# A change to a kernel

A Trainium2 kernel in raw Bass. Each change is traced through the code before it is run; then its result is given, and at the end why.

## The inputs

The reference program's inputs, by name, type and shape:

~~~text
L0_attn_x: float32 [4, 1024, 128]
L0_attn_qkv_w: float32 [128, 16, 192]
L0_attn_qkv_b: float32 [16, 192]
L0_attn_out_w: float32 [16, 64, 128]
L0_attn_out_b: float32 [128]
L0_ffn_w_gate: int32 [384, 128]
L0_ffn_w_up: int32 [384, 128]
L0_ffn_w_down: int32 [128, 384]
L1_attn_ln_w: float32 [128]
L1_attn_ln_b: float32 [128]
L1_attn_w_slow: float32 [128, 3088]
L1_attn_w_out: float32 [1024, 128]
L1_ffn_Wg: float32 [128, 8]
L1_ffn_W1: float32 [8, 128, 256]
L1_ffn_b1: float32 [8, 256]
L1_ffn_W2: float32 [8, 256, 128]
L1_ffn_b2: float32 [8, 128]
~~~

## The kernel

This version passes the check below. Parts that the changes do not touch are left out, as marked.

~~~python
from contextlib import ExitStack
import concourse.bass as bass
from concourse import mybir
F32 = mybir.dt.float32
F32R = mybir.dt.float32r
BF16 = mybir.dt.bfloat16
I32 = mybir.dt.int32
ALU = mybir.AluOpType
ACT = mybir.ActivationFunctionType
AX = mybir.AxisListType
P = 128
E = 128
B, S = 4, 1024
ROWS = S // P
H, D = 16, 64
PAIRS = H // 2
HID = 384
NHID = HID // P
X, XH, NXB = 8, 256, 2
TOP = 2
QG = 2
GB = ROWS // QG
# ... lines 23 to 27 left out
CREDIT = 1
SCORES = 2 * ROWS
FLIPS = GB + 2 * GB
def flips_before(qb):
    return qb if qb < GB else GB + 2 * (qb - GB)
def block_kernel(nc, x, qkv_w, qkv_b, out_w, out_b, w_gate, w_up, w_down, ln_w, ln_b, w_slow, w_out,
                 Wg, W1, b1, W2, b2, out):
    top = ExitStack()
    with top:
        def sem(name):
            return top.enter_context(nc.semaphore(name))
# ... lines 39 to 42 left out
        pair = [psum("pair0", [P, 1024]), psum("pair1", [P, 1024])]
# ... lines 44 to 46 left out
        x1 = sbuf("x1", [P, B, ROWS, E])
        ident = sbuf("ident", [P, P])
        columns = sbuf("columns", [P, COLUMNS])
        minus_half = sbuf("minus_half", [P, ROWS])
        eps = sbuf("eps", [P, ROWS])
        slow_sb = sbuf("slow_sb", [P, 3, H * D])
        beta_w = sbuf("beta_w", [P, H])
        wout_sb = sbuf("wout_sb", [P, PAIRS, E])
# ... lines 55 to 57 left out
        kept = pair, flip, accum, misc, x1, ident, columns, minus_half, eps
        late = slow_sb, beta_w, wout_sb, wg_sb, b2_sb, late_loaded
# ... lines 60 to 62 left out
def layer0(nc, sem, sbuf, kept, x, qkv_w, qkv_b, out_w, out_b, w_gate, w_up, w_down, ln_w, ln_b, w_slow, w_out, Wg, b1, b2, late):
    pair, flip, accum, misc, x1, ident, columns, minus_half, eps = kept
    slow_sb, beta_w, wout_sb, wg_sb, b2_sb, late_loaded = late
    bq8, bk = columns[:, 0:H], columns[:, H:2 * H]
    ctx = ExitStack()
    with ctx:
        def sb(name, shape, dt=F32):
            return sbuf(name, shape, dt, ctx)
# ... lines 71 to 75 left out
        outw_sb = sb("outw_sb", [P, PAIRS, E])
# ... lines 77 to 79 left out
        xn_all = sb("xn_all", [P, B, ROWS, E])
        xn = sb("xn", [P, ROWS, E])
        xnT = sb("xnT", [P, S])
        stats = sb("stats", [P, ROWS, 6])
        mv = sb("mv", [P, ROWS, 2])
        rstd = sb("rstd", [P, ROWS])
# ... lines 86 to 90 left out
        v_sb = sb("v_sb", [P, ROWS, 2 * D])
# ... lines 92 to 97 left out
        probs_T = sb("probs_T", [P, 2, ROWS, 512])
        att_T = sb("att_T", [P, PAIRS, S])
# ... lines 100 to 135 left out
        with nc.Block() as block:
            @block.sync
            def _(sp):
# ... lines 139 to 153 left out
                with sp.Fori(0, B) as b:
                    with sp.Fori(0, PAIRS) as n:
                        sp.wait_ge(v_made, b * PAIRS + n + CREDIT)
# ... lines 157 to 161 left out
            def _(pool):
# ... lines 163 to 186 left out
                pool.dma_start(wout_sb[:], w_out.rearrange("(n p) e -> p n e", p=P)).then_inc(late_loaded, 16)
                pool.dma_start(wg_sb[:], Wg).then_inc(late_loaded, 16)
                pool.dma_start(b2_sb[:], b2).then_inc(late_loaded, 16)
                with pool.Fori(0, B) as b:
# ... lines 191 to 193 left out
                    pool.tensor_tensor(xn[:], xn_all[:, bass.ds(b, 1), :, :].rearrange("p a r e -> p (a r) e"),
                                       zero[:].unsqueeze(1).broadcast_to([P, ROWS, E]), ALU.add).then_inc(xn_placed, 1)
                    pool.wait_ge(small_loaded, 32)
                    pool.tensor_tensor(x1[:, bass.ds(b, 1), :, :].rearrange("p a r e -> p (a r) e"),
                                       x1[:, bass.ds(b, 1), :, :].rearrange("p a r e -> p (a r) e"),
                                       outb_bc[:].unsqueeze(1).broadcast_to([P, ROWS, E]), ALU.add).then_inc(xob_ready, 1)
                    with pool.Fori(0, PAIRS) as n:
                        pool.wait_ge(pair_loaded, 80 * (b * PAIRS + n + 1))
# ... lines 202 to 205 left out
            def _(act):
# ... lines 207 to 209 left out
                def keep_part(it, n, h, c):
# ... lines 211 to 213 left out
                    act.activation((q_st, k_hi)[c][h][:], pair[h][:], ACT.Identity, bias=bias[:, bass.ds(2 * n + h, 1)]
                                   ).then_inc(hi_kept, 1)
                def softmax(it, qb, h):
                    i = 2 * qb + h
                    act.wait_ge(max_ready, it * SCORES + i + 1)
                    act.activation(probs[:, h, qb % 2, 0:P * (qb + 1)], pair[h][:, columns_of(qb)], ACT.Exp,
                                   bias=neg_max[:, i:i + 1], accum_out=row_sum[:, i:i + 1]).then_inc(probs_ready, 1)
                def keep_flip(it, qb, h):
# ... lines 222 to 225 left out
                    act.activation(probs_T[:, h, key0 + lo:key0 + qb + 1, at:at + P],
                                   flip[1][:, 0:P * (qb + 1 - lo)].rearrange("p (k q) -> p k q", q=P),
                                   ACT.Copy).then_inc(flip1_kept, 1)
                def keep_recip(it, g):
                    act.wait_ge(recip_flipped, it * QG + g + 1 + CREDIT)
                    act.wait_ge(att_kept, it * QG + g + CREDIT)
                    act.activation(recip_T[:], misc[:], ACT.Copy).then_inc(recipT_kept, 1)
# ... lines 233 to 236 left out
                def unit(it, n, more):
# ... lines 238 to 250 left out
                    for qb in range(5, ROWS - 1):
# ... lines 252 to 254 left out
                    for h in range(2):
                        if more:
                            keep_part(it + 1, n + 1, h, 0)
                        keep_flip(it, ROWS - 1, h)
# ... lines 259 to 264 left out
                with act.Fori(0, B) as b:
                    act.wait_ge(xn_flipped1, b + 1 + CREDIT)
                    act.activation(xnT[:, 512:1024], flip[1][:], ACT.Copy).then_inc(xnT_act, 1)
                    for c in range(2):
                        for h in range(2):
                            keep_part(b * PAIRS, 0, h, c)
                    for j in range(NHID):
                        act.wait_ge(gate_ready, b * NHID + j + 1)
                        act.wait_ge(hid_kept, b * NHID + j + CREDIT)
                        act.activation(act_gate[:], pair[0][:], ACT.Silu).then_inc(silu_ready, 1)
                    begin(b * PAIRS)
                    with act.Fori(0, PAIRS - 1) as n:
                        unit(b * PAIRS + n, n, True)
                    unit(b * PAIRS + PAIRS - 1, PAIRS - 1, False)
            @block.vector
            def _(dve):
# ... lines 281 to 286 left out
                with dve.Fori(0, B) as b:
                    dve.wait_ge(x_loaded, 16 * B)
                    rows = [x1[:, bass.ds(b, 1), r, :].rearrange("p a e -> p (a e)") for r in range(ROWS)]
                    for r in range(ROWS):
# ... lines 291 to 294 left out
                    for r in range(ROWS):
# ... lines 296 to 298 left out
                    for r in range(ROWS):
# ... lines 300 to 305 left out
                dve.tensor_copy(gate_T[:], pair[0][:, 0:HID]).then_inc(setup_copied, 1)
                dve.tensor_copy(up_T[:], pair[0][:, HID:2 * HID]).then_inc(setup_copied, 1)
                dve.tensor_copy(down_T[:], pair[1][:, 0:HID]).then_inc(setup_copied, 1)
                dve.tensor_copy(columns[:], pair[1][:, 512:512 + COLUMNS]).then_inc(setup_copied, 1)
# ... lines 310 to 313 left out
                def keep_rest(it, n, h, c):
# ... lines 315 to 317 left out
                    dve.scalar_tensor_tensor((q_st, k_lo)[c][h][rows, :], pair[h][rows, :], bias[rows, bass.ds(2 * n + h, 1)],
                                             (q_st, k_hi)[c][h][rows, :].bitcast(F32), ALU.add, ALU.subtract
                                             ).then_inc(lo_kept, 1)
                def maximum(it, qb, h):
                    i = 2 * qb + h
                    dve.wait_ge(scores_ready, it * SCORES + i + 1)
                    dve.tensor_reduce(out=neg_max[:, i:i + 1], in_=pair[h][:, columns_of(qb)], axis=AX.X,
# ... lines 325 to 352 left out
                def unit(it, n, more):
# ... lines 354 to 367 left out
                    for qb in range(5, ROWS - 1):
# ... lines 369 to 371 left out
                    for h in range(2):
                        if more:
                            keep_rest(it + 1, n + 1, h, 0)
                        keep_flip(it, ROWS - 1, h)
# ... lines 376 to 382 left out
                with dve.Fori(0, B) as b:
                    dve.wait_ge(xn_flipped0, b + 1)
                    dve.tensor_copy(xnT[:, 0:512], flip[0][:]).then_inc(xnT_dve, 1)
                    for c in range(2):
                        for h in range(2):
                            keep_rest(b * PAIRS, 0, h, c)
                    for j in range(NHID):
                        dve.wait_ge(silu_ready, b * NHID + j + 1)
                        dve.wait_ge(up_ready, b * NHID + j + 1)
                        dve.tensor_tensor(hid_T[:, j, :], pair[1][:], act_gate[:], ALU.mult).then_inc(hid_kept, 1)
                    begin(b * PAIRS, 0)
                    with dve.Fori(0, PAIRS - 1) as n:
                        unit(b * PAIRS + n, n, True)
                    unit(b * PAIRS + PAIRS - 1, PAIRS - 1, False)
# ... lines 397 to 402 left out
            def _(pe):
# ... lines 404 to 409 left out
                for w in range(2):
                    for j in range(NHID):
                        pe.transpose(pair[0][:, w * HID + j * P:w * HID + (j + 1) * P], raw_f[:, w, j * P:(j + 1) * P], ident[:])
                for j in range(NHID):
                    pe.transpose(pair[1][:, j * P:(j + 1) * P], raw_f[:, 2, j * P:(j + 1) * P], ident[:])
                pe.transpose(pair[1][:, 512:512 + COLUMNS], stage[:], ident[0:COLUMNS, 0:COLUMNS]).then_inc(setup_flipped, 1)
                pe.wait_ge(mask_made, 2)
                pe.wait_ge(setup_copied, 4)
                def project(it, h, c):
                    if c:
                        pe.wait_ge(lo_kept, 4 * it + h + 1)
                    for half in range(2):
                        last = pe.matmul(pair[h][:, 512 * half:512 * (half + 1)],
# ... lines 423 to 425 left out
                def project_values(it):
                    for r in range(ROWS):
# ... lines 428 to 430 left out
                def score(it, qb, h):
# ... lines 432 to 439 left out
                    for lo in range(0, L, 512):
                        w = max(2 * P, min(512, L - lo))
                        for k, part in enumerate((k_hi, k_lo)):
                            pe.matmul(pair[h][:, at + lo:at + lo + w], lhsT=q_st[h][:, P * qb:P * (qb + 1)],
                                      rhs=part[h][:, lo:lo + w], start=k == 0, stop=k == 1 and lo + 512 < L)
                    pe.matmul(pair[h][:, at + L - P:at + L], lhsT=ident_bf[:], rhs=mask[:], start=False, stop=True
                              ).then_inc(scores_ready, 1)
                def flip_probs(it, qb, h):
# ... lines 448 to 450 left out
                    for f, before, lo, hi in todo:
                        pe.wait_ge((flip0_kept, flip1_kept)[f], before)
# ... lines 453 to 463 left out
                def weigh(it, g):
                    done = it * FLIPS + flips_before(GB * (g + 1)) + CREDIT
                    pe.wait_ge(flip0_kept, done)
                    pe.wait_ge(flip1_kept, done)
# ... lines 468 to 480 left out
                def unit(it, more):
# ... lines 482 to 498 left out
                    for qb in range(5, ROWS - 1):
# ... lines 500 to 504 left out
                    for h in range(2):
                        if more:
                            pe.wait_ge(probs_ready, it * SCORES + 2 * (ROWS - 1) + h + 1 + CREDIT)
                            project(it + 1, h, 0)
                        flip_probs(it, ROWS - 1, h)
# ... lines 510 to 517 left out
                with pe.Fori(0, B) as b:
                    pe.wait_ge(xn_placed, b + 1)
                    pe.wait_ge(x1_kept, 2 * b + CREDIT)
                    for r in range(ROWS):
# ... lines 522 to 527 left out
                    pe.wait_ge(q_scaled, b * PAIRS + 1)
                    for c in range(2):
                        for h in range(2):
                            project(b * PAIRS, h, c)
                    for j in range(NHID):
                        for h, w_T in enumerate((gate_T, up_T)):
                            if j == 0:
                                pe.wait_ge(lo_kept, 4 * PAIRS * b + 2 + h + 1)
# ... lines 536 to 539 left out
                            for half in range(2):
                                last = pe.matmul(pair[h][:, 512 * half:512 * (half + 1)], lhsT=w_T[:, P * j:P * (j + 1)],
# ... lines 542 to 545 left out
                    begin(b * PAIRS)
                    with pe.Fori(0, PAIRS - 1) as n:
                        unit(b * PAIRS + n, True)
                    unit(b * PAIRS + PAIRS - 1, False)
                    pe.wait_ge(outw_loaded, 16)
                    pe.wait_ge(att_kept, (b + 1) * PAIRS * QG + CREDIT)
                    for r in range(ROWS):
                        dst = flip[r // GB][:, P * (r % GB):P * (r % GB + 1)]
                        for n2 in range(PAIRS):
                            pe.matmul(dst, lhsT=att_T[:, n2, P * r:P * (r + 1)], rhs=outw_sb[:, n2, :], start=n2 == 0, stop=False)
                        for j in range(NHID):
                            last = pe.matmul(dst, lhsT=hid_T[:, j, P * r:P * (r + 1)], rhs=down_T[:, P * j:P * (j + 1)],
# ... lines 558 to 560 left out
def layer1(nc, sem, sbuf, kept, W1, W2, late, out):
    pair, flip, accum, misc, x1, ident, columns, minus_half, eps = kept
    slow_sb, beta_w, wout_sb, wg_sb, b2_sb, late_loaded = late
    b1_col, lnw_col, lnb_col = columns[:, 2 * H:2 * H + X * NXB], columns[:, COLUMNS - 2:COLUMNS - 1], columns[:, COLUMNS - 1:COLUMNS]
    HD = H * D
    PARTS = 3 * B
    XS = X // B
    PRODS = 2 * B - 1
    SUMS = B - 1
    STEPS = SUMS * (SUMS + 1) // 2 - SUMS
    HALVES = 2 * B
    ctx = ExitStack()
    with ctx:
        def sb(name, shape, dt=F32):
            return sbuf(name, shape, dt, ctx)
        w1_sb = sb("w1_sb", [P, X, XH])
        w2_sb = sb("w2_sb", [P, X, NXB, E])
        experts_loaded = sem("experts_loaded")
        stats1 = sb("stats1", [P, B, 6])
        mv_n, mv_h = sb("mv_n", [P, B, 2]), sb("mv_h", [P, B, 2])
        rstd_n, rstd_h = sb("rstd_n", [P, B]), sb("rstd_h", [P, B])
        nrm = sb("nrm", [P, B, E])
        hat = sb("hat", [P, B, E])
        nrm_T = sb("nrm_T", [P, B * P])
        h_T = sb("h_T", [P, B * P])
        small = sb("small", [P, B * (H + X)])
        sig = sb("sig", [P, 2, B * H])
        beta = sb("beta", [P, B, H])
        gate = sb("gate", [P, B, X])
        stat4 = sb("stat4", [P, 4, B])
        above = sb("above", [P, B, X, X])
        equal = sb("equal", [P, B, X, X])
        earlier = sb("earlier", [P, X, X])
        rank = sb("rank", [P, B, X])
        score = sb("score", [P, B, X])
        score_T = sb("score_T", [X, B * P])
        e_buf = sb("e_buf", [P, 2, HD])
# ... lines 598 to 603 stand in the diff
        kk = sb("kk", [P, B, H])
        qk = sb("qk", [P, B, H])
        U = sb("U", [P, B, B, H])
        tmp = sb("tmp", [P, B, B, H])
        M = sb("M", [P, B, H])
        terms = [sb("terms0", [P, B - 1, HD]), sb("terms1", [P, B, HD])]
        outs_T = sb("outs_T", [P, 2, PAIRS, P])
        hid = sb("hid", [P, 2, NXB, B * P])
        earlier_step, earlier_made = sem("earlier_step"), sem("earlier_made")
        u_cleared, norm_step, gate_step, row_step = sem("u_cleared"), sem("norm_step"), sem("gate_step"), sem("row_step")
        inv_step, varn_step = sem("inv_step"), sem("varn_step")
        varn_ready, rstdn_ready, varh_ready, rstdh_ready = sem("varn_ready"), sem("rstdn_ready"), sem("varh_ready"), sem("rstdh_ready")
        nrm_ready, hat_ready, resid_ready = sem("nrm_ready"), sem("hat_ready"), sem("resid_ready")
        nrm_flipped, hat_flipped, nrmT_kept, hT_kept = sem("nrm_flipped"), sem("hat_flipped"), sem("nrmT_kept"), sem("hT_kept")
        small_made, small_kept, beta_low, beta_exp = sem("small_made"), sem("small_kept"), sem("beta_low"), sem("beta_exp")
# ... lines 619 to 625 stand in the diff
        terms_ready, sum_step, sum_ready = sem("terms_ready"), sem("sum_step"), sem("sum_ready")
        out_flipped, outT_kept = sem("out_flipped"), sem("outT_kept")
        attn_ready, fin_ready, stored = sem("attn_ready"), sem("fin_ready"), sem("stored")
        out_v = out.rearrange("s (t p) e -> t p s e", p=P)
        def heads(ap):
            return ap.rearrange("p (h d) -> p h d", h=H)
        def rows_of(t):
            return x1[:, :, bass.ds(t, 1), :].rearrange("p s a e -> p s (a e)")
        def row_of(t, s):
            return x1[:, s, bass.ds(t, 1), :].rearrange("p a e -> p (a e)")
        def tiles(engine, body):
            body(0, True, False)
            with engine.Fori(1, ROWS - 1) as t:
                body(t, False, False)
            body(ROWS - 1, False, True)
        with nc.Block() as block:
            @block.sync
            def _(sp):
                sp.dma_start(w1_sb[:], W1.rearrange("x e h -> e x h")).then_inc(experts_loaded, 16)
                sp.dma_start(w2_sb[:], W2.rearrange("x (j p) e -> p x j e", p=P)).then_inc(experts_loaded, 16)
                with sp.Fori(0, ROWS) as t:
                    sp.wait_ge(fin_ready, t + 1)
                    sp.dma_start(out_v[t], rows_of(t)).then_inc(stored, 16)
                sp.wait_ge(stored, 16 * ROWS)
            @block.gpsimd
            def _(pool):
                pool.memset(earlier[:], 1.0).then_inc(earlier_step, 1)
                pool.wait_ge(earlier_step, 1)
                pool.affine_select(out=earlier[:], in_=earlier[:], compare_op=ALU.is_gt, fill=0.0, base=0,
                                   pattern=[[1, X], [-1, X]], channel_multiplier=0).then_inc(earlier_made, 1)
                def deviation(t, mv, rstd, ready, step, done):
                    pool.wait_ge(ready, t + 1)
                    pool.tensor_tensor(rstd[:], mv[:, :, 1], eps[:, 0:B], ALU.add).then_inc(varn_step, 1)
                    pool.wait_ge(varn_step, 2 * t + step)
                    pool.tensor_tensor(rstd[:], rstd[:], minus_half[:, 0:B], ALU.pow).then_inc(done, 1)
# ... lines 661 to 668 left out
                def products(t, s, first):
                    dst = prod[s % 2]
                    pool.wait_ge(qk_kept, 2 * (B * t + s + 1))
                    if s >= 2 or not first:
                        pool.wait_ge(prod_used, B * t + s - 1)
                    if s:
                        pool.tensor_tensor(dst[:, 0:s, :], ks[:, 0:s, :],
                                           ks[:, s:s + 1, :].broadcast_to([P, s, HD]), ALU.mult).then_inc(prod_ready, 1)
                    pool.tensor_tensor(dst[:, s:2 * s + 1, :], ks[:, 0:s + 1, :],
                                       qs[:, s % 2:s % 2 + 1, :].broadcast_to([P, s + 1, HD]), ALU.mult).then_inc(prod_ready, 1)
# ... lines 679 to 698 left out
                    sums(t, 1)
                    products(t, 3, first)
                    if not last:
                        residual(t + 1)
                norm_deviation(0)
                hat_deviation(0)
                residual(0)
                tiles(pool, tile)
                sums(ROWS - 1, 2)
                sums(ROWS - 1, 3)
            @block.scalar
            def _(act):
                def begin(t):
                    act.wait_ge(nrm_flipped, t + 1)
                    act.activation(nrm_T[:], flip[0][:], ACT.Copy).then_inc(nrmT_kept, 1)
                    act.wait_ge(hat_flipped, t + 1)
                    act.activation(h_T[:], flip[1][:], ACT.Identity, bias=lnb_col, scale=lnw_col).then_inc(hT_kept, 1)
                    act.wait_ge(small_made, t + 1)
                    act.activation(small[:], flip[0][:, 0:B * (H + X)], ACT.Copy).then_inc(small_kept, 1)
                    act.wait_ge(small_kept, t + 1)
                    act.activation(sig[:, 0, :], small[:, 0:B * H], ACT.Relu, scale=-1.0).then_inc(beta_low, 1)
                    act.activation(sig[:, 1, :], small[:, 0:B * H], ACT.Abs).then_inc(beta_low, 1)
                    act.wait_ge(beta_low, 2 * t + 2)
                    act.activation(sig[:], sig[:], ACT.Exp, scale=-1.0).then_inc(beta_exp, 1)
                    act.wait_ge(logit_ready, t + 1)
                    act.activation(gate[:], gate[:], ACT.Exp).then_inc(gate_exp, 1)
                def exps(t, s, first):
                    for k in range(2):
                        act.wait_ge(part_ready, PARTS * t + 3 * s + k + 1)
                        if s or not first:
                            act.wait_ge(qk_kept, 2 * (B * t + s - 1) + k + 1)
                        act.activation(e_buf[:, k, :], pair[(3 * s + k) % 2][:], ACT.Relu, scale=-1.0).then_inc(low_ready, 1)
                        act.wait_ge(low_ready, 2 * (B * t + s) + k + 1)
# ... lines 732 to 740 stand in the diff
                        if e >= 2 or not first:
                            act.wait_ge(y_ready, X * t + e - 1)
                        act.activation(hid[:, e % 2, j, :], flip[j][:], ACT.Relu,
                                       bias=b1_col[:, NXB * e + j:NXB * e + j + 1]).then_inc(hid_kept, 1)
                def keep_out(t, r):
                    for j in range(2):
                        act.wait_ge(out_flipped, HALVES * t + 2 * r + j + 1)
                        act.activation(outs_T[:, r % 2, PAIRS // 2 * j:PAIRS // 2 * (j + 1), :].rearrange("p n q -> p (n q)"),
                                       flip[j][:], ACT.Copy).then_inc(outT_kept, 1)
                def keep_scores(t, first):
                    act.wait_ge(score_flipped, t + 1)
                    if not first:
                        act.wait_ge(attn_ready, t)
                    act.activation(score_T[:], flip[1][0:X, :], ACT.Copy).then_inc(scoreT_kept, 1)
                def tile(t, first, last):
                    for s in range(B):
                        keep_values(t, s, first)
                        if s < B - 1:
                            exps(t, s + 1, first)
                        relus(t, XS * s + 1, first)
                        if s < B - 1:
                            relus(t, XS * (s + 1), first)
                        if s == 2:
                            keep_scores(t, first)
                        if s >= 2:
                            keep_out(t, s - 2)
                        elif not first:
                            keep_out(t - 1, s + 2)
                    if not last:
                        begin(t + 1)
                        exps(t + 1, 0, False)
                        relus(t + 1, 0, False)
                begin(0)
                exps(0, 0, True)
                relus(0, 0, True)
                tiles(act, tile)
                for r in range(2, B):
                    keep_out(ROWS - 1, r)
            @block.vector
# ... lines 780 to 792 stand in the diff
                        last = dve.bn_stats(stats1[:, s, :], src(s))
                    last.then_inc(norm_step, 1)
                    dve.wait_ge(norm_step, 2 * t + step)
                    dve.memset(eps[:, 0:B], EPS)
                    for s in range(B):
                        last = dve.bn_aggr(mv[:, s, :], stats1[:, s, :])
                    last.then_inc(ready, 1)
                def normalise(src, dst, mv, rstd, rstd_ready, done, t):
                    dve.wait_ge(rstd_ready, t + 1)
                    for s in range(B):
                        last = dve.tensor_scalar(dst[:, s, :], src(s), mv[:, s, 0:1], rstd[:, s:s + 1],
                                                 ALU.subtract, ALU.mult)
                    last.then_inc(done, 1)
                def norm_statistics(t):
                    statistics(lambda s: row_of(t, s), mv_n, 1, varn_ready, t)
                def norm(t):
                    normalise(lambda s: row_of(t, s), nrm, mv_n, rstd_n, rstdn_ready, nrm_ready, t)
                    dve.wait_ge(nrm_ready, t + 1)
                    statistics(lambda s: nrm[:, s, :], mv_h, 2, varh_ready, t)
# ... lines 812 to 818 stand in the diff
                    logits = small[:, B * H:B * (H + X)].rearrange("p (s x) -> p s x", s=B)
                    dve.wait_ge(small_kept, t + 1)
                    link(dve.tensor_reduce(out=mx, in_=logits, axis=AX.X, op=ALU.max))
                    dve.tensor_tensor(gate[:], logits, over(mx), ALU.subtract).then_inc(logit_ready, 1)
                    dve.wait_ge(beta_exp, t + 1)
                    link(dve.tensor_scalar(sig[:, 1, :], sig[:, 1, :], 1.0, None, ALU.add))
                    link(dve.reciprocal(sig[:, 1, :], sig[:, 1, :]))
                    link(dve.tensor_tensor(beta[:].rearrange("p s h -> p (s h)"), sig[:, 0, :], sig[:, 1, :], ALU.mult))
                    dve.wait_ge(gate_exp, t + 1)
                    link(dve.tensor_reduce(out=total, in_=gate[:], axis=AX.X, op=ALU.add))
                    link(dve.reciprocal(inv, total))
                    link(dve.tensor_tensor(gate[:], gate[:], over(inv), ALU.mult))
                    mine = gate[:].unsqueeze(3).broadcast_to([P, B, X, X])
                    other = gate[:].unsqueeze(2).broadcast_to([P, B, X, X])
                    dve.tensor_tensor(above[:], other, mine, ALU.is_gt)
                    link(dve.tensor_tensor(equal[:], other, mine, ALU.is_equal))
                    dve.wait_ge(earlier_made, 1)
                    link(dve.tensor_tensor(equal[:], equal[:], earlier[:].unsqueeze(1).broadcast_to([P, B, X, X]), ALU.mult))
                    link(dve.tensor_tensor(above[:], above[:], equal[:], ALU.add))
                    link(dve.tensor_reduce(out=rank[:], in_=above[:], axis=AX.X, op=ALU.add))
                    link(dve.scalar_tensor_tensor(rank[:], rank[:], float(TOP), gate[:], ALU.is_lt, ALU.mult))
                    link(dve.tensor_reduce(out=top_sum, in_=rank[:], axis=AX.X, op=ALU.add))
                    link(dve.reciprocal(inv, top_sum))
                    dve.tensor_tensor(score[:], rank[:], over(inv), ALU.mult).then_inc(score_ready, 1)
                    dve.wait_ge(score_ready, t + 1)
                def keep(t, s):
                    for k, dst in enumerate((qs[:, s % 2, :], ks[:, s, :])):
                        dve.wait_ge(e_ready, 2 * (B * t + s) + k + 1)
                        dve.scalar_tensor_tensor(dst, pair[(3 * s + k) % 2][:], 0.0, e_buf[:, k, :],
                                                 ALU.max, ALU.add).then_inc(qk_kept, 1)
                def invert(t, s):
                    base = 3 * (B * t + s)
                    dve.wait_ge(qk_kept, 2 * (B * t + s + 1))
                    dve.tensor_reduce(out=inv_qk[:, s, 0, :], in_=heads(qs[:, s % 2, :]), axis=AX.X, op=ALU.add)
                    dve.tensor_reduce(out=inv_qk[:, s, 1, :], in_=heads(ks[:, s, :]), axis=AX.X, op=ALU.add).then_inc(inv_step, 1)
                    dve.wait_ge(inv_step, base + 1)
                    dve.reciprocal(inv_qk[:, s, :, :], inv_qk[:, s, :, :]).then_inc(inv_step, 1)
                    dve.wait_ge(inv_step, base + 2)
                    dve.tensor_tensor(U[:, s, s, :], inv_qk[:, s, 1, :], beta[:, s, :], ALU.mult).then_inc(inv_step, 1)
                    dve.wait_ge(inv_step, base + 3)
                    dve.scalar_tensor_tensor(decay[:, s, :], inv_qk[:, s, 1, :], -1.0, U[:, s, s, :], ALU.mult, ALU.mult)
                def gather(t, e):
                    dve.wait_ge(y_ready, X * t + e + 1)
                    if e == 0:
                        dve.wait_ge(resid_ready, t + 1)
                    for s in range(B):
# ... lines 865 to 871 stand in the diff
                        dve.tensor_reduce(out=kk[:, 0:r, :], in_=src[:, 0:r, :].rearrange("p s (h d) -> p s h d", h=H),
# ... lines 873 to 878 stand in the diff
                                               kk[:, 0:r, :].unsqueeze(2).broadcast_to([P, r, r, H]), ALU.mult))
                        if r > 1:
                            link(dve.tensor_reduce(out=U[:, r, 0:r, :], in_=tmp[:, 0:r, 0:r, :].rearrange("p s u h -> p u h s"),
                                                   axis=AX.X, op=ALU.add))
                        link(dve.tensor_tensor(U[:, r, 0:r, :], U[:, r, 0:r, :] if r > 1 else tmp[:, 0, 0:1, :],
                                               decay[:, r:r + 1, :].broadcast_to([P, r, H]), ALU.mult))
                    n = r + 1
                    link(dve.tensor_tensor(tmp[:, 0:n, 0:n, :], U[:, 0:n, 0:n, :],
                                           qk[:, 0:n, :].unsqueeze(2).broadcast_to([P, n, n, H]), ALU.mult))
                    if r:
                        link(dve.tensor_reduce(out=M[:, 0:n, :], in_=tmp[:, 0:n, 0:n, :].rearrange("p s u h -> p u h s"),
                                               axis=AX.X, op=ALU.add))
                    link(dve.tensor_tensor(M[:, 0:n, :], M[:, 0:n, :] if r else tmp[:, 0, 0:1, :],
# ... lines 892 to 898 stand in the diff
                                      vs[:, 0:n, :].rearrange("p s (h d) -> p (s h) d", h=H),
                                      M[:, 0:n, :].rearrange("p s h -> p (s h)").unsqueeze(2).broadcast_to([P, n * H, D]),
                                      ALU.mult).then_inc(terms_ready, 1)
                def finish(t):
                    dve.wait_ge(y_kept, X * (t + 1))
                    dve.wait_ge(attn_ready, t + 1)
# ... lines 905 to 940 stand in the diff
            def _(pe):
                pe.wait_ge(late_loaded, 16 * 7)
                pe.wait_ge(experts_loaded, 32)
                def begin(t, very_first):
                    pe.wait_ge(nrm_ready, t + 1)
                    if not very_first:
                        pe.wait_ge(outT_kept, HALVES * (t - 1) + 3)
                    for s in range(B):
                        last = pe.transpose(flip[0][:, P * s:P * (s + 1)], nrm[:, s, :], ident[:])
                    last.then_inc(nrm_flipped, 1)
                    pe.wait_ge(hat_ready, t + 1)
                    if not very_first:
                        pe.wait_ge(outT_kept, HALVES * (t - 1) + 4)
                    for s in range(B):
                        last = pe.transpose(flip[1][:, P * s:P * (s + 1)], hat[:, s, :], ident[:])
                    last.then_inc(hat_flipped, 1)
                    pe.wait_ge(nrmT_kept, t + 1)
                    for s in range(B):
                        pe.matmul(flip[0][:, B * H + X * s:B * H + X * (s + 1)], lhsT=nrm_T[:, P * s:P * (s + 1)], rhs=wg_sb[:],
                                  start=True, stop=True)
                    pe.wait_ge(hT_kept, t + 1)
                    for s in range(B):
                        last = pe.matmul(flip[0][:, H * s:H * (s + 1)], lhsT=h_T[:, P * s:P * (s + 1)], rhs=beta_w[:],
                                         start=True, stop=True)
                    last.then_inc(small_made, 1)
                def project(t, s, c, first):
                    n = 3 * s + c
                    if c == 2:
                        pe.wait_ge(qk_kept, 2 * (B * t + s) + 1)
                    elif c == 1 and (s or not first):
                        pe.wait_ge(vs_kept, B * t + s)
                    elif c == 0 and (s or not first):
                        pe.wait_ge(qk_kept, 2 * (B * t + s))
                    for half in range(2):
                        last = pe.matmul(pair[n % 2][:, 512 * half:512 * (half + 1)], lhsT=h_T[:, P * s:P * (s + 1)],
                                         rhs=slow_sb[:, c, 512 * half:512 * (half + 1)], start=True, stop=True)
                    last.then_inc(part_ready, 1)
                def hidden(t, e, first):
                    for j in range(NXB):
                        if e == 0:
                            pe.wait_ge((small_kept, hT_kept)[j], t + 1)
                        elif e % XS and (e > 3 * XS or (e > XS and not first)):
                            pe.wait_ge(outT_kept, HALVES * t + 2 * (e // XS - 3) + j + 1)
# ... lines 984 to 990 left out
                        pe.wait_ge(y_kept, X * t + e)
                    for s in range(B):
                        for j in range(NXB):
                            last = pe.matmul(accum[:, P * s:P * (s + 1)], lhsT=hid[:, e % 2, j, P * s:P * (s + 1)],
                                             rhs=w2_sb[:, e, j, :], start=j == 0, stop=j == NXB - 1)
                    last.then_inc(y_ready, 1)
                def flip_scores(t):
                    pe.wait_ge(score_ready, t + 1)
                    pe.wait_ge(hid_kept, NXB * (X * t + 3 * XS + 1))
                    for s in range(B):
                        last = pe.transpose(flip[1][0:X, P * s:P * (s + 1)], score[:, s, :], ident[:])
                    last.then_inc(score_flipped, 1)
                def flip_out(t, r, now, slot):
                    if r:
                        pe.wait_ge(sum_ready, SUMS * t + r)
                    else:
                        pe.wait_ge(terms_ready, B * t + 1)
                    for j in range(2):
                        if now is None:
                            pe.wait_ge(outT_kept, HALVES * t + 2 * (r - 1) + j + 1)
                        elif r == 0 and j == 1:
                            pe.wait_ge(scoreT_kept, t + 1)
                        else:
                            pe.wait_ge(hid_kept, X * NXB * now + NXB * min(XS * (slot + 1), X - 1) + j + 1)
                        for n in range(PAIRS // 2):
                            at = P * (PAIRS // 2 * j + n)
                            last = pe.transpose(flip[j][:, P * n:P * (n + 1)], terms[r % 2][:, 0, at:at + P], ident[:])
                        last.then_inc(out_flipped, 1)
                def join(t, r, first):
                    if r == 0:
                        pe.wait_ge(scoreT_kept, t + 1)
                        if not first:
                            pe.wait_ge(fin_ready, t)
                    dst = misc[:, P * r:P * (r + 1)]
                    pe.matmul(dst, lhsT=score_T[:, P * r:P * (r + 1)], rhs=b2_sb[:], start=True, stop=False)
                    pe.wait_ge(outT_kept, HALVES * t + 2 * (r + 1))
                    for n in range(PAIRS):
                        last = pe.matmul(dst, lhsT=outs_T[:, r % 2, n, :], rhs=wout_sb[:, n, :], start=False, stop=n == PAIRS - 1)
                    if r == B - 1:
                        last.then_inc(attn_ready, 1)
                def start(t, first):
                    for c in range(2):
                        project(t, 0, c, first)
                    hidden(t, 0, first)
                def tile(t, first, last):
                    for s in range(B):
                        project(t, s, 2, first)
                        if s < B - 1:
                            for c in range(2):
                                project(t, s + 1, c, first)
                        hidden(t, XS * s + 1, first)
                        expert(t, XS * s, first)
                        if s < B - 1:
                            hidden(t, XS * (s + 1), first)
                        if s == 2:
                            flip_scores(t)
                        if s >= 2:
                            flip_out(t, s - 2, t, s)
                        elif not first:
                            flip_out(t - 1, s + 2, t, s)
                        expert(t, XS * s + 1, first)
                        if s >= 2:
                            join(t, s - 2, first)
                        elif not first:
                            join(t - 1, s + 2, False)
                    if not last:
                        begin(t + 1, False)
                        start(t + 1, False)
                begin(0, True)
                start(0, True)
                tiles(pe, tile)
                for r in range(2, B):
                    flip_out(ROWS - 1, r, None, None)
                    join(ROWS - 1, r, False)
_INS = ['L0_attn_x', 'L0_attn_qkv_w', 'L0_attn_qkv_b', 'L0_attn_out_w', 'L0_attn_out_b', 'L0_ffn_w_gate', 'L0_ffn_w_up',
# ... lines 1066 to 1081 left out
~~~

## The check

Each version is built for the chip and then run in the instruction-level simulator with its race detector on. The run must end, and the outputs must be finite and agree with the reference within bounds. A version can fail by a data race, a semaphore race, a deadlock, NaN or inf, wrong values, a read of memory that it has not written, or a refusal by the build. The simulator fills memory that was never written with NaN and refuses most reads of bytes that still belong to an earlier tile.

## Change 1, to the kernel above

~~~diff
--- before.py
+++ after.py
@@ -598,6 +598,7 @@
         qs = sb("qs", [P, 2, HD])
         ks = sb("ks", [P, B, HD])
         vs = sb("vs", [P, B, HD])
+        v_next = sb("v_next", [P, HD])
         inv_qk = sb("inv_qk", [P, B, 2, H])
         decay = sb("decay", [P, B, H])
         prod = [sb("prod0", [P, 2 * B - 3, HD]), sb("prod1", [P, 2 * B - 1, HD])]
@@ -619,7 +620,7 @@
         logit_ready, gate_exp = sem("logit_ready"), sem("gate_exp_l1")
         score_ready, score_flipped, scoreT_kept = sem("score_ready"), sem("score_flipped"), sem("scoreT_kept")
         part_ready, low_ready, e_ready = sem("part_ready"), sem("low_ready"), sem("e_ready")
-        qk_kept, vs_kept = sem("qk_kept"), sem("vs_kept")
+        qk_kept, vs_kept, v0_placed = sem("qk_kept"), sem("vs_kept"), sem("v0_placed")
         hid_ready, hid_kept = sem("hid_ready"), sem("hid_kept_l1")
         y_ready, y_kept = sem("y_ready"), sem("y_kept")
         prod_ready, prod_used = sem("prod_ready"), sem("prod_used")
@@ -732,9 +733,12 @@
                         act.activation(e_buf[:, k, :], e_buf[:, k, :], ACT.Exp, scale=-1.0).then_inc(e_ready, 1)
                 def keep_values(t, s, first):
                     act.wait_ge(part_ready, PARTS * t + 3 * s + 3)
-                    if not first:
+                    if s == 1 and not first:
                         act.wait_ge(terms_ready, B * t)
-                    act.activation(vs[:, s, :], pair[(3 * s + 2) % 2][:], ACT.Copy).then_inc(vs_kept, 1)
+                    act.activation(vs[:, s, :] if s else v_next[:], pair[(3 * s + 2) % 2][:], ACT.Copy).then_inc(vs_kept, 1)
+                    if s == 1:
+                        act.wait_ge(vs_kept, B * t + 1)
+                        act.activation(vs[:, 0, :], v_next[:], ACT.Copy).then_inc(v0_placed, 1)
                 def relus(t, e, first):
                     for j in range(NXB):
                         act.wait_ge(hid_ready, X * NXB * t + NXB * e + j + 1)
@@ -780,13 +784,13 @@
             def _(dve):
                 dve.memset(U[:], 0.0).then_inc(u_cleared, 1)
                 dve.wait_ge(u_cleared, 1)
-                def links(done, total, t):
+                def links(done, steps, t, total, before):
                     count = [0]
                     def link(op):
                         op.then_inc(done, 1)
                         count[0] += 1
-                        assert count[0] <= total
-                        dve.wait_ge(done, total * t + count[0])
+                        assert count[0] <= steps
+                        dve.wait_ge(done, total * t + before + count[0])
                     return link
                 def statistics(src, mv, step, ready, t):
                     for s in range(B):
@@ -812,7 +816,7 @@
                 def norm_of_norm(t):
                     normalise(lambda s: nrm[:, s, :], hat, mv_h, rstd_h, rstdh_ready, hat_ready, t)
                 def gates(t):
-                    link = links(gate_step, GATES, t)
+                    link = links(gate_step, GATES, t, GATES, 0)
                     mx, total, top_sum, inv = (stat4[:, k, :] for k in range(4))
                     def over(ap):
                         return ap.unsqueeze(2).broadcast_to([P, B, X])
@@ -865,7 +869,7 @@
                         last = dve.scalar_tensor_tensor(row_of(t, s), accum[:, P * s:P * (s + 1)], score[:, s, e:e + 1],
                                                         row_of(t, s), ALU.mult, ALU.add)
                     last.then_inc(y_kept, 1)
-                def mixing(t, r, link):
+                def sum_products(t, r):
                     src = prod[r % 2]
                     dve.wait_ge(prod_ready, PRODS * t + 2 * r + 1)
                     if r:
@@ -873,6 +877,8 @@
                                           axis=AX.X, op=ALU.add)
                     dve.tensor_reduce(out=qk[:, 0:r + 1, :], in_=src[:, r:2 * r + 1, :].rearrange("p s (h d) -> p s h d", h=H),
                                       axis=AX.X, op=ALU.add).then_inc(prod_used, 1)
+                def mixing(t, r):
+                    link = links(row_step, LINKS[r], t, sum(LINKS), sum(LINKS[:r]))
                     dve.wait_ge(prod_used, B * t + r + 1)
                     if r:
                         link(dve.tensor_tensor(tmp[:, 0:r, 0:r, :], U[:, 0:r, 0:r, :],
@@ -892,7 +898,8 @@
                                            inv_qk[:, r, 0:1, :].broadcast_to([P, n, H]), ALU.mult))
                 def row(t, r, first):
                     n = r + 1
-                    dve.wait_ge(vs_kept, B * t + n)
+                    dve.wait_ge(v0_placed, t + 1)
+                    dve.wait_ge(vs_kept, B * t + max(n, 2))
                     if r >= 2 or not first:
                         dve.wait_ge(out_flipped, HALVES * t + 2 * (r - 1))
                     dve.tensor_tensor(terms[r % 2][:, 0:n, :].rearrange("p s (h d) -> p (s h) d", h=H),
@@ -905,36 +912,42 @@
                     dve.tensor_tensor(rows_of(t), misc[:].rearrange("p (s e) -> p s e", s=B), rows_of(t), ALU.add
                                       ).then_inc(fin_ready, 1)
                 def tile(t, first, last):
-                    link = links(row_step, ROW_LINKS, t)
                     for s in range(B):
                         keep(t, s)
-                        if s == 0 and not first:
-                            row(t - 1, B - 1, False)
                         if s:
                             gather(t, XS * s - 1)
+                        if s == 0 and not first:
+                            sum_products(t - 1, B - 1)
+                            gather(t, 0)
+                            mixing(t - 1, B - 1)
+                            row(t - 1, B - 1, False)
                         if s == 2 and not first:
                             finish(t - 1)
                         if s == 3 and not last:
                             norm_of_norm(t + 1)
                         invert(t, s)
-                        if s == 0 and not last:
+                        if s == 1 and not last:
                             norm_statistics(t + 1)
-                        gather(t, XS * s)
+                        if s:
+                            sum_products(t, s - 1)
+                        if s or first:
+                            gather(t, XS * s)
                         if s == 2 and not last:
                             norm(t + 1)
                         if s:
-                            mixing(t, s - 1, link)
+                            mixing(t, s - 1)
                             row(t, s - 1, first)
                     gather(t, X - 1)
                     if not last:
                         gates(t + 1)
-                    mixing(t, B - 1, link)
-                GATES, ROW_LINKS = 14, 19
+                GATES, LINKS = 14, (2, 5, 6, 6)
                 norm_statistics(0)
                 norm(0)
                 norm_of_norm(0)
                 gates(0)
                 tiles(dve, tile)
+                sum_products(ROWS - 1, B - 1)
+                mixing(ROWS - 1, B - 1)
                 row(ROWS - 1, B - 1, False)
                 finish(ROWS - 1)
             @block.tensor
~~~

### Trace

1. The diff, in order:
 - Adds SBUF `v_next` [P, 1024] F32, 4096 bytes per partition.
 - Adds semaphore `v0_placed`.
 - `keep_values`: s=0 now fills `v_next`; the `terms_ready` wait moves to s=1; a second ACT copy puts `v_next` in `vs[:, 0, :]`.
 - `links` takes steps, total and before; `gates` passes GATES, GATES, 0.
 - `mixing` splits into `sum_products` (reads `prod`, writes `kk`, `qk`) and `mixing` (writes `tmp`, `U`, `M`).
 - `row` waits on `v0_placed`, and on `vs_kept` with `max(n, 2)`.
 - DVE `tile`: the last row's `mixing` leaves the end of tile t and goes into tile t+1 after `keep(t, 0)`; `norm_statistics` moves to s=1; gathers are reordered.
 - The tail adds `sum_products` and `mixing` for the last tile.

2. Space: growth is 4 KiB per partition. The full total cannot be formed, since allocation lines are left out.

3. Link counts. Row 0 has `tmp` and `M`: 2. Row 1 has `tmp`, `U` product, `tmp`, reduce and `M`: 5. Rows 2 and 3 add the `r > 1` reduce: 6 each. The sum is 19, the old ROW_LINKS. For t=1, r=2 the base is 19 + 7 = 26, and the preceding links number 19 + 2 + 5. The counts agree.

4. Is `vs` protected? `row(t-1, 3)` reads `vs[:, 0:4]` and raises `terms_ready` to 4t. ACT at s=1 waits for `B * t` before writing `vs[1]`, then `vs[0]`; the writes at s=2 and s=3 come later on the same strict FIFO. For the first tile there is no earlier reader. The copy's read of `v_next` is preceded by `act.wait_ge(vs_kept, B * t + 1)`, which the s=0 increment meets. This WAR closes.

5. Can `v_next` be overwritten before it is copied? `row(t, 0)` waits for `v0_placed` at t+1. DVE later runs `keep(t+1, 0)`, whose `qk_kept` lets PE run `project(t+1, 0, 2)`, and its `part_ready` gates ACT's next write. That chain orders the overwrite. Readers of `vs[0]` have the `v0_placed` wait, and row 0 asks for `vs_kept` 4t+2, which covers s=1. Both operands of the new copy are F32 in SBUF, legal on ACT.

6. Is there a cycle at the start of tile 1? DVE runs `keep(1, 0)`, `sum_products(0, 3)`, `gather(1, 0)`. The gather needs `y_ready` 9. PE reaches `expert(1, 0)` after `project(1, 1, 1)`, which waits for `vs_kept` 4+1 = 5; ACT now supplies that without `terms_ready`. DVE then reaches `row(0, 3)`, whose `out_flipped` target is 4, from the rows flipped in tile 0. `terms_ready` becomes 4 and ACT's s=1 proceeds. No cycle appears there. The Pool position of `norm_deviation(t + 1)` relative to `sums(t - 1, 2)` is left out, so the moved `norm_statistics` cannot be traced on Pool.

7. Are `U`, `decay` and `inv_qk` overwritten before the moved `mixing(t-1, 3)`? `invert(t, 0)` still follows that block in the s=0 pass, so `U[:, 0, 0, :]`, `decay[:, 0]` and `inv_qk[:, 0]` keep their old values until `mixing` is done. `beta` is rewritten by `gates(t)`, but `mixing` does not read `beta`. `prod[1]` is rewritten by `products(t, 1)` only after `prod_used` reaches 4t, which `sum_products(t-1, 3)` gives. These close.

8. What waits went with `mixing(t, B - 1, link)` at the end of the tile? It began with `dve.wait_ge(prod_ready, PRODS * t + 2 * r + 1)`, for r=3 the value 7t+7. Per tile, `products` raises 1 + 2 + 2 + 2 = 7, so this wait meant that both Pool multiplies of `products(t, 3)` were done before DVE entered tile t+1. Now the wait sits in `sum_products(t-1, B-1)`, which comes after `keep(t, 0)`.

9. Does `keep(t, 0)` touch what `products(t-1, 3)` reads? The Pool reads are `ks[:, 0:s, :]` and `ks[:, 0:s + 1, :]` with s=3, so rows 0 to 3, including row 0 in both. `keep(t, 0)` writes `qs[:, 0, :]` and `ks[:, 0, :]`. The qs write is clear: `products(t-1, 3)` reads `qs[1]`, and `products(t-1, 2)` was waited for in `sum_products(t-1, 2)`. The `ks[:, 0, :]` write overlaps.

10. Does another path order that write? Take t=1. The writer waits only for `e_ready` 9 and 10. ACT makes these from `part_ready`, from PE `project(1, 0, c)`, whose waits are `vs_kept` 4, `qk_kept` 8 and, through `begin(1)`, `nrm_ready`, `hat_ready`, `nrmT_kept`, `hT_kept` and `outT_kept` 4. The last goes back to `flip_out(0, 1)` and `sum_ready` 1, which is Pool's `sums(t, 1)`, and that stands before `products(t, 3, first)` in Pool's program. It says nothing about the products.

11. The DVE side before `keep(1, 0)`: `sum_products(0, 2)` waits for `prod_ready` 5, short of 7; `gather(0, 6)` and `gather(0, 7)` wait for `y_ready`; `gates(1)` waits for `small_kept`, `beta_exp` and `gate_exp`, raised by ACT, and for `earlier_made`, which Pool raises at its start. `norm_of_norm(1)` waits for a deviation that `begin(1)` also needs, but not for anything shown to follow `products(0, 3)`. `resid_ready` 2 would cover it, since `residual(t + 1)` follows the products on Pool, but that wait is in `gather(1, 0)`, after the keep. Nothing orders the pair.

12. Is the window real? `products(0, 3)` multiplies 3 × 1024 then 4 × 1024 elements per partition on Pool, and the Trainium skill's GPSIMD page puts two-input work at about 2.6 cycles per element, roughly 15 µs. DVE and Pool have separate streams joined only by semaphores, so DVE can write `ks[0]` during that work.

13. Weighing. The riskiest move looked like the `vs` double buffer, and it is closed. The uncovered access is DVE's `ks[:, 0, :]` write in tile 1 against Pool's read in `products(0, 3)`; the order is absent on every schedule, and recurs each tile. Wrong values could follow, but the race detector should report the pair first. The forecast is a data race on `ks`.

Verdict before the run: it fails with a data race (chance of passing: 6 in 100).

### Result

The version was refused by the build.

~~~text
AssertionError: ran out of SBUF while allocating tensor hid (dt.float32[128, 2, 2, 512]); need 8192B, have 5056B (base=224288, top=229344)
  line 62, in block_kernel: layer1(nc, sem, sbuf, kept, W1, W2, late, out)
  line 612, in layer1: hid = sb("hid", [P, 2, NXB, B * P])
  line 575, in sb: return sbuf(name, shape, dt, ctx)
  line 40, in sbuf: return where.enter_context(nc.sbuf_tensor(name, shape, dt))
~~~

## Trying a fix

The allocator refuses `hid`: [P, 2, 2, 512] in F32 needs 8192 bytes per partition, and 229344 - 224288 leaves 5056. The new `v_next` takes 4096 before it. Without that line 9152 bytes would be free and 960 would remain, so step 2 saw the growth but not the shortage of 3136. The staging row has to stay, without new bytes. `outs_T[:, 1]` holds 1024 F32 values and is idle in that interval: `join(t - 1, 1)` reads it before PE runs `project(t, 0, 2)`, and `keep_out(t - 1, 3)` refills it after the copy in `keep_values(t, 1, first)`. A wait on `v0_placed` after the copy orders that refill. Steps 8 to 11 also hold: `keep(t, 0)` may overwrite `ks[:, 0, :]` under Pool's `products(t - 1, 3)`, so DVE needs `prod_ready` at `PRODS * t` first.

~~~diff
--- before.py
+++ after.py
@@ -599,5 +599,4 @@
         ks = sb("ks", [P, B, HD])
         vs = sb("vs", [P, B, HD])
-        v_next = sb("v_next", [P, HD])
         inv_qk = sb("inv_qk", [P, B, 2, H])
         decay = sb("decay", [P, B, H])
@@ -610,4 +609,5 @@
         terms = [sb("terms0", [P, B - 1, HD]), sb("terms1", [P, B, HD])]
         outs_T = sb("outs_T", [P, 2, PAIRS, P])
+        v_next = outs_T[:, 1, :, :].rearrange("p n q -> p (n q)")
         hid = sb("hid", [P, 2, NXB, B * P])
         earlier_step, earlier_made = sem("earlier_step"), sem("earlier_made")
@@ -736,8 +736,9 @@
                     if s == 1 and not first:
                         act.wait_ge(terms_ready, B * t)
-                    act.activation(vs[:, s, :] if s else v_next[:], pair[(3 * s + 2) % 2][:], ACT.Copy).then_inc(vs_kept, 1)
+                    act.activation(vs[:, s, :] if s else v_next, pair[(3 * s + 2) % 2][:], ACT.Copy).then_inc(vs_kept, 1)
                     if s == 1:
                         act.wait_ge(vs_kept, B * t + 1)
-                        act.activation(vs[:, 0, :], v_next[:], ACT.Copy).then_inc(v0_placed, 1)
+                        act.activation(vs[:, 0, :], v_next, ACT.Copy).then_inc(v0_placed, 1)
+                        act.wait_ge(v0_placed, t + 1)
                 def relus(t, e, first):
                     for j in range(NXB):
@@ -914,4 +915,6 @@
                 def tile(t, first, last):
                     for s in range(B):
+                        if s == 0 and not first:
+                            dve.wait_ge(prod_ready, PRODS * t)
                         keep(t, s)
                         if s:
~~~

Removing the allocation restores the old total, so `hid` fits with 960 bytes left. PE order, through `part_ready`, puts the last read of `outs_T[:, 1]` before the staging write, and the ACT wait puts the refill after the copy. The `prod_ready` wait restores the order for `ks[:, 0, :]` that the end of each tile used to give. The main remaining risk is the unprinted Pool order around the moved `norm_statistics`, which could deadlock. Chance of passing: 70 in 100.

The patched version passed the check.

The run confirms that the patched version builds and that the check reports nothing more; it was not run on a chip. The patch cures the fault for the check and keeps every move of the change. The `prod_ready` wait stands before all of `keep(t, 0)`, so it also holds back the `qs` write, which needs no such order. No run tested ACT's `v0_placed` wait alone. The forecast's doubt about Pool rested on left-out lines.

## Why change 1 failed

The deciding rule is the allocator's limit: every live SBUF tensor made with `nc.sbuf_tensor` takes its own bytes in each partition. The Trainium skill's SBUF page gives 224 KiB per partition, less 16 KiB of DMA scratch. Before the change, a margin smaller than one row of 1024 F32 values was all that let the layout fit.

The order on `ks[:, 0, :]` is a second matter, reasoned from the code and not shown by a run. Engines are ordered only through semaphores, and a buffer that another engine reads may be overwritten only when a wait, direct or through a chain of waits, puts the write after the last read. Before the change, the `mixing` at the end of each tile gave that wait.

On a chip. The build refuses this version, so no program exists and nothing reaches a chip.

The trace in hindsight. Step 2 went wrong by what it left out, not by its numbers: "The full total cannot be formed, since allocation lines are left out." It left the 4 KiB of growth unjudged, yet a lower bound was enough. The printed `layer1` tensors with `v_next` and `hid` sum to 181760 bytes. `x1`, `ident`, `minus_half`, `eps`, `slow_sb`, `beta_w` and `wout_sb` add 33408, counted as F32, since the default type of `sbuf` is on left-out lines. That makes 215168 against about 208 KiB, over before any unprinted tensor is counted. Without `v_next` the same sum is 211072, which is within the limit.

Step 13 therefore ranked a fault of the simulated run above a refusal that comes before any run. The race of steps 8 to 12 was never run, since the failing version was not built. Its reasoning agrees with the printed code. The patched version does not have this fault, because `dve.wait_ge(prod_ready, PRODS * t)` now precedes the `ks[:, 0, :]` write.

When a change adds an SBUF buffer to a kernel with many large tensors, sum the printed shapes of the tensors that are live together as a lower bound and compare it with the usable space of about 208 KiB, even if some allocations are not shown.
